# A change to a kernel

A Trainium2 kernel in raw Bass. Each change is traced through the code before it is run; then its result is given, and at the end why.

## The kernel

This version passes the check below. Parts that the changes do not touch are left out, as marked.

~~~python
from contextlib import ExitStack
import concourse.bass as bass
from concourse import mybir
F32 = mybir.dt.float32
I32 = mybir.dt.int32
U32 = mybir.dt.uint32
F32R = mybir.dt.float32r
BF16 = mybir.dt.bfloat16
ALU = mybir.AluOpType
ACT = mybir.ActivationFunctionType
AX = mybir.AxisListType
P = 128
# ... lines 13 to 15 left out
HEADS = 8
GROUPS = 2
REP = HEADS // GROUPS
LAT = 32
EXPERTS = 8
BLOCK = 2 * P
# ... lines 22 to 24 left out
class Item:
    def __init__(self, group, off, count, size=4):
        self.group, self.off, self.count, self.size = group, off, count, size
        self.parity, self.slot = off % 2, off % 4
    def shift(self, d):
        return Item(self.group, self.off + d, self.count, self.size)
    def pair_shift(self, d):
        return Item(self.group, self.off // 2 + d, self.count // 2, self.size // 2)
    def exists(self):
        return not isinstance(self.group, int) or 0 <= self.size * self.group + self.off < self.count
    def n(self, per, k=0):
        return self.group * (self.size * per) + (self.off * per + k) if per else k
    def uses(self, per=16, ring=2):
        return self.group * (self.size // ring * per) + (self.off // ring + 1) * per
def wait(eng, sem, value):
    if not isinstance(value, int) or value > 0:
        eng.wait_ge(sem, value)
# ... lines 42 to 45 left out
def in_fours(eng, count, step, before=1, after=1, first=1):
    for i in range(-before, 4 * first):
        step(Item(0, i, count))
    if first < count // 4 - 1:
        with eng.Fori(first, count // 4 - 1) as j:
            for off in range(4):
                step(Item(j, off, count))
    for i in range(count - 4, count + after):
        step(Item(0, i, count))
def build(nc, x, wq, wk_down, wv_down, wk_up, wv_up, wo, g1, be1, mix_w, mix_b, g2, be2, router_w, w1, b1, w2, b2, out):
    NB, T, D = x.shape
    F = w1.shape[2]
    FT = F // P
    QT = T // P
    assert D == P and QT == 2 and NB % 8 == 0 and FT == 4
    TILES = NB * QT
    SCALE = float(P) ** -0.5
    HB = HEADS
    x_t = x.rearrange("b (t p) d -> b p t d", p=P)
    pair_t = out.rearrange("b t d -> (b t) d").rearrange("(n t p) d -> n p t d", n=NB // 2, p=P)
    TOKENS = NB * T
    REGION = TOKENS + BLOCK
    BLOCKS = 2 * TOKENS // BLOCK + EXPERTS
    SPARE = EXPERTS * REGION
    assert BLOCKS % 4 == 0
    queue_d = nc.dram_tensor("queue_scratch", [SPARE + EXPERTS * BLOCK, ROW], F32).ap()
# ... lines 72 to 78 stand in the diff
            return ctx.enter_context(nc.semaphore(name))
        bank = [ctx.enter_context(nc.psum_tensor(f"bank{i}", [P, 512], F32)) for i in range(8)]
        SC, PT, YL, PA, PC = bank[0:2], bank[2], bank[3], bank[4:6], bank[6:8]
        ident = sb("ident", [P, P])
        ident_bf = sb("ident_bf", [P, P], BF16)
# ... lines 84 to 97 stand in the diff
        wkv_lo = sb("wkv_lo", [P, GROUPS, 4, LAT], F32R)
        wvo = sb("wvo", [P, GROUPS, P])
        vecT = sb("vecT", [P, 36])
        mix_sb = sb("mix_sb", [P, P])
        mixb_bc = sb("mixb_bc", [P, P])
        m1 = sb("m1", [P, P])
        c1 = sb("c1", [P, P])
        rw_sb = sb("rw_sb", [P, EXPERTS])
# ... lines 106 to 112 stand in the diff
        ones_bf = sb("ones_bf", [P, P], BF16)
        pad_rows = sb("pad_rows", [P, 2, ROW])
# ... lines 115 to 120 stand in the diff
        xT_lo = sb("xT_lo", [P, T], F32R, part=attention)
        qs = sb("qs", [P, 2, HEADS, T], F32R, part=attention)
        ks = sb("ks", [P, 2, GROUPS, T], F32R, part=attention)
        vT = sb("vT", [P, GROUPS, T], part=attention)
        v_sb = sb("v_sb", [P, 2, QT, GROUPS, LAT], part=attention)
        negm = sb("negm", [P, 2, QT, HEADS], part=attention)
# ... lines 127 to 134 stand in the diff
        st1 = sb("st1", [P, QT, 6], part=attention)
        mv1 = sb("mv1", [P, QT, 2], part=attention)
        ve1 = sb("ve1", [P, QT], part=attention)
        r1 = sb("r1", [P, QT], part=attention)
        u1 = sb("u1", [P, 3, QT], part=attention)
        rr1 = sb("rr1", [P, QT], part=attention)
# ... lines 141 to 176 left out
        steps_of = sb("steps_of", [P, TOKENS // BLOCK], part=attention)
        block_no = sb("block_no", [P, BLOCKS], part=attention)
        region = sb("region", [P, EXPERTS], part=attention)
        amount = sb("amount", [P, EXPERTS], part=attention)
        filled = sb("filled", [P, EXPERTS, TOKENS // BLOCK], part=attention)
# ... lines 182 to 184 left out
        past = sb("past", [P, BLOCKS, EXPERTS], part=attention)
        past_n = sb("past_n", [P, BLOCKS, EXPERTS], part=attention)
        block_expert = sb("block_expert", [P, BLOCKS], part=attention)
        block_start = sb("block_start", [P, BLOCKS], part=attention)
        block_row = sb("block_row", [P, BLOCKS], part=attention)
# ... lines 190 to 197 stand in the diff
        gate_b = sb("gate_b", [P, 2, 2])
        dest = sb("dest", [P, 4, 2], U32)
        yb = sb("yb", [P, 4, 2, D])
        yv = sb("yv", [P, 2, 2, RT, D])
        acc1 = sb("acc1", [P, RT, D])
# ... lines 203 to 205 left out
        ve3 = sb("ve3", [P, RT])
        r3 = sb("r3", [P, 2, RT])
        mr3 = sb("mr3", [P, RT])
        nb3 = sb("nb3", [P, 2, RT])
        o_sb = sb("o_sb", [P, 2, RT, D])
# ... lines 211 to 218 stand in the diff
        xb_in = [S[f"xb_in{i}"] for i in range(4)]
        y_sent = [S[f"y_sent{i}"] for i in range(4)]
        yv_in = [S["yv_in0"], S["yv_in1"]]
        o_out = [S["o_out0"], S["o_out1"]]
        w_in = [S[f"w_in{i}"] for i in range(5)]
        const_ready, set_pe, set_act, set_dve = (S[n] for n in "const_ready set_pe set_act set_dve".split())
        s1_pe, s1_act, s1_dve = S["s1_pe"], S["s1_act"], S["s1_dve"]
        sc_done, max_done, exp_done, pt_done, pv_done = (S[n] for n in "sc_done max_done exp_done pt_done pv_done".split())
        pt_act, pt_dve = S["pt_act"], S["pt_dve"]
        a_pe, a_act, a_dve, a_pool = (S[n] for n in "a_pe a_act a_dve a_pool".split())
        b_pe, b_act, b_dve, b_pool = (S[n] for n in "b_pe b_act b_dve b_pool".split())
        r_pe, r_act, r_dve, r_pool = (S[n] for n in "r_pe r_act r_dve r_pool".split())
# ... lines 231 to 237 stand in the diff
        S1 = 7
        A_PE, A_ACT, A_DVE, A_POOL = 3, 2, 7, 9
        B_PE, B_ACT, B_DVE, B_POOL = 3, 2, 9, 4
        R_DVE = 30
# ... lines 242 to 248 stand in the diff
            if h in ACT_HEADS:
                wait(eng, pt_act, b.n(NA, sum(k <= h for k in ACT_HEADS)))
            else:
                wait(eng, pt_dve, b.n(ND, sum(k <= h and k not in ACT_HEADS for k in range(HEADS))))
        def lag(b, h, d):
            return b.shift((h - d) // HEADS), (h - d) % HEADS
        block = ctx.enter_context(nc.Block())
        @block.sync
        def _(sp):
            sp.dma_start(wq_sb[:], wq.rearrange("d (h k) -> d h k", h=HEADS)).then_inc(w_in[0], 16)
            sp.dma_start(up_sb[:, 0, :], wk_up).then_inc(w_in[0], 16)
            sp.dma_start(up_sb[:, 1, :], wv_up).then_inc(w_in[0], 16)
            sp.dma_start(wkv_sb[:, 0], wk_down.rearrange("d (g l) -> d g l", g=GROUPS)).then_inc(w_in[0], 16)
            sp.dma_start(wkv_sb[:, 1], wv_down.rearrange("d (g l) -> d g l", g=GROUPS)).then_inc(w_in[0], 16)
            sp.dma_start(wo_sb[:], wo.rearrange("(h k) d -> k h d", h=HEADS)).then_inc(w_in[1], 16)
            sp.dma_start(vec_sb[0:32, :], b1.rearrange("e (f p) -> (e f) p", p=P)).then_inc(w_in[2], 16)
            for n, v in enumerate((g1, be1, g2, be2)):
                sp.dma_start(vec_sb[32 + n:33 + n, :], v.rearrange("(a d) -> a d", a=1)).then_inc(w_in[2], 16)
# ... lines 267 to 275 stand in the diff
                    wait(sp, s1_pe, c.n(S1, 1 - 2 * S1))
                    sp.dma_start(xq[:, p], x_t[dyn(c)]).then_inc(xq_in[p], 16)
                c, p = i, i.parity
# ... lines 279 to 284 stand in the diff
            for n in range(EXPERTS):
                sp.dma_start(queue_d[SPARE + n * BLOCK:SPARE + (n + 1) * BLOCK, :].rearrange("(m p) d -> p m d", p=P),
                             pad_rows[:]).then_inc(pads_sent, 16)
            in_fours(sp, NB, step, **LAG)
            sp.wait_ge(plan_dve, 1)
            for e in range(EXPERTS):
                end = sp.value_load(pads_i[0:1, e:e + 1], min_val=0, max_val=SPARE - BLOCK)
                sp.dma_start(queue_d[bass.ds(end, BLOCK), :].rearrange("(m p) d -> p m d", p=P),
                             pad_rows[:]).then_inc(pads_sent, 16)
            sp.wait_ge(pads_sent, 2 * EXPERTS * 16)
            for p in range(2):
                sp.wait_ge(queued[p], QUEUED * NB // 4)
            sp.wait_ge(plan_dve, PLAN)
            def step(i):
                c, p = i, i.slot
                if c.exists():
                    row = sp.value_load(rows_i[0:1, bass.ds(c.n(1), 1)], min_val=0, max_val=SPARE + (EXPERTS - 1) * BLOCK)
                    wait_apart(sp, t_done, c.n(1, -3), S["apart_sp"])
                    wait_apart(sp, dest_done, c.n(5, -15), S["apart_sp"])
# ... lines 304 to 306 left out
            for p in range(4):
                sp.wait_ge(y_sent[p], 32 * BLOCKS // 4)
            def step(i):
                c, p = i.shift(1), i.shift(1).parity
                if c.exists():
                    wait(sp, fin_dve, c.n(FIN, 2 - 2 * FIN))
                    for k in range(2):
                        sp.dma_start(yv[:, p, k], y_t[c.n(1)][:, k]).then_inc(yv_in[p], 16)
                c, p = i.shift(-1), i.shift(-1).parity
                if c.exists():
                    wait(sp, fin_act, c.n(RT, RT))
                    sp.dma_start(pair_t[c.n(1)], o_sb[:, p]).then_inc(o_out[p], 16)
            in_fours(sp, NB // 2, step, before=2, after=1)
            for p in range(2):
                sp.wait_ge(o_out[p], 16 * NB // 4)
        @block.gpsimd
        def _(pool):
# ... lines 324 to 352 left out
            def wait(eng, sem, value):
                wait_apart(eng, sem, value, S["apart_pool"])
            def fetch(q):
# ... lines 356 to 363 left out
                pool.tensor_copy(stage[:, q.parity], rows_all[:, bass.ds(q.n(RT), RT), :]).then_inc(r_pool, 1)
# ... lines 365 to 375 left out
            def step(i):
# ... lines 377 to 381 left out
                if c.exists():
                    wait(pool, b_dve, c.n(B_DVE, 6))
                    pool.tensor_scalar(ve2[:], mv2[:, :, 1], EPS, None, ALU.add, ALU.bypass).then_inc(b_pool, 1)
                    wait(pool, b_pool, c.n(B_POOL, 1))
                    pool.tensor_tensor(r2[:], ve2[:], half_neg[:, 0:QT], ALU.pow).then_inc(b_pool, 1)
                    pool.tensor_tensor(x12[:, bass.ds(c.n(QT), QT), :], x1[:], x2[:], ALU.add).then_inc(b_pool, 1)
                    wait(pool, b_dve, c.n(B_DVE, 8))
                    pool.tensor_copy(rows_all[:, bass.ds(c.n(QT), QT), 0:D], z2[:]).then_inc(b_pool, 1)
                enqueue(q, range(0, 3) if even else range(6, 8))
                c = i.shift(-1)
                if c.exists():
                    wait(pool, a_dve, c.n(A_DVE, 7))
                    pool.tensor_scalar(ve1[:], mv1[:, :, 1], EPS, None, ALU.add, ALU.bypass).then_inc(a_pool, 1)
# ... lines 395 to 397 left out
                    pool.tensor_tensor(x1[:], a_sb[:], mv1[:, :, 0].unsqueeze(2).broadcast_to([P, QT, D]),
                                       ALU.subtract).then_inc(a_pool, 1)
                    wait(pool, a_pool, c.n(A_POOL, 3))
                    pool.tensor_tensor(x1[:], x1[:], r1[:].unsqueeze(2).broadcast_to([P, QT, D]),
                                       ALU.mult).then_inc(a_pool, 1)
                    wait(pool, a_pool, c.n(A_POOL, 4))
                    pool.tensor_tensor(x1c[:], x1[:], c1[:].unsqueeze(1).broadcast_to([P, QT, D]),
                                       ALU.add).then_inc(a_pool, 1)
                    pool.tensor_tensor(u1[:, 0], mv1[:, :, 1], r1[:], ALU.mult).then_inc(a_pool, 1)
                    wait(pool, a_pool, c.n(A_POOL, 6))
                    pool.tensor_tensor(u1[:, 1], u1[:, 0], r1[:], ALU.mult).then_inc(a_pool, 1)
                    wait(pool, a_pool, c.n(A_POOL, 7))
                    pool.tensor_scalar(u1[:, 2], u1[:, 1], EPS, None, ALU.add, ALU.bypass).then_inc(a_pool, 1)
# ... lines 411 to 415 left out
            def step(i):
                c, p = i, i.slot
                if c.exists():
                    wait(pool, y_scaled, c.n(2, 2))
                    wait(pool, dest_done, c.n(5, 5))
# ... lines 421 to 426 left out
            def step(i):
                c, p = i, i.parity
                if c.exists():
                    wait(pool, fin_dve, c.n(FIN, FIN))
                    wait(pool, fin_act, c.n(RT, -RT))
                    pool.tensor_scalar(ve3[:], mv3[:, p, :, 1], EPS, None, ALU.add, ALU.bypass).then_inc(fin_pool, 1)
                    wait(pool, fin_pool, c.n(4, 1))
                    pool.tensor_tensor(r3[:, p], ve3[:], half_neg[:], ALU.pow).then_inc(fin_pool, 1)
                    wait(pool, fin_pool, c.n(4, 2))
                    pool.tensor_tensor(mr3[:], mv3[:, p, :, 0], r3[:, p], ALU.mult).then_inc(fin_pool, 1)
                    wait(pool, fin_pool, c.n(4, 3))
                    pool.tensor_scalar(nb3[:, p], mr3[:], -1.0, None, ALU.mult, ALU.bypass).then_inc(fin_pool, 1)
            in_fours(pool, NB // 2, step, before=0, after=0)
        @block.tensor
        def _(pe):
            mm = nc.tensor.matmul
            tr = nc.tensor.transpose
            pe.wait_ge(w_in[0], 80)
            pe.wait_ge(const_ready, CONSTS)
            for n in range(2):
                ins = tr(bank[0][:, n * LAT:(n + 1) * LAT], up_sb[:, n, :], ident[0:LAT, 0:LAT])
            ins.then_inc(set_pe, 1)
            for h in range(HEADS):
                ins = tr(bank[1 + h // 4][:, (h % 4) * P:(h % 4 + 1) * P], wq_sb[:, h, :], ident[:])
            ins.then_inc(set_pe, 1)
            pe.wait_ge(w_in[2], 16 * 8)
            tr(bank[3][:, 0:36], vec_sb[:], ident[0:36, 0:36]).then_inc(set_pe, 1)
            pe.wait_ge(set_act, 2)
            for h in range(HEADS):
                ins = mm(bank[4][:, h * LAT:(h + 1) * LAT], wqT[:, h, :], upT[:, 0, :], start=True, stop=True)
            ins.then_inc(set_pe, 1)
            pe.wait_ge(w_in[1], 16)
            for h in range(HEADS):
                g, r = divmod(h, REP)
                ins = mm(bank[5][LAT * r:LAT * (r + 1), g * P:(g + 1) * P], upT[:, 1, :], wo_sb[:, h, :],
                         start=True, stop=True)
            ins.then_inc(set_pe, 1)
# ... lines 464 to 475 stand in the diff
                g, p, bk = h // REP, b.parity, SC[h % 2]
                if h == 0:
                    wait(pe, s1_dve, b.n(S1, 2))
                if h % 2 == 0:
                    wait(pe, s1_act, b.n(S1, 4 + h // 2))
                    wait(pe, s1_dve, b.n(S1, 3 + h // 2))
                wait(pe, exp_done, b.n(HB, h - 1))
                for t in range(QT):
                    mm(bk[:, t * T:(t + 1) * T], qs[0:96, p, h, t * P:(t + 1) * P], ks[0:96, p, g, :],
                       start=True, stop=False, skip_group_check=True)
                    ins = mm(bk[:, t * T + t * P:t * T + (t + 1) * P], ident_bf[:], mask_bf[:],
                             start=False, stop=True, skip_group_check=True)
                ins.then_inc(sc_done, 1)
            def transpose_probs(b, h):
                wait(pe, exp_done, b.n(HB, h + 1))
                copied(pe, *lag(b, h, 1))
                for n in range(3):
                    ins = tr(PT[:, n * P:(n + 1) * P], probs[:, h % 4, n * P:(n + 1) * P], ident[:])
                ins.then_inc(pt_done, 1)
            def values(b, h):
# ... lines 496 to 498 left out
                if h == 0:
                    wait(pe, s1_dve, b.n(S1, 7))
# ... lines 501 to 507 left out
            def s1(c, slot):
# ... lines 509 to 512 left out
                wait(pe, s1_dve, c.n(S1, k - 1))
# ... lines 514 to 517 left out
                elif k == 6:
                    wait_apart(pe, s1_act, c.n(S1, 3), S["apart_pe"])
                    for t in range(QT):
                        for g in range(GROUPS):
                            o = (t * GROUPS + g) * LAT
                            ins = tr(pa[:, o:o + LAT], vT[96:128, g, t * P:(t + 1) * P], ident[96:128, 96:128])
                else:
                    hi, lo = (wkv_hi, wkv_lo) if k == 1 else (wq_hi, wq_lo)
                    rows = 4 * LAT if k == 1 else 3 * LAT
                    if k == 3:
                        wait(pe, s1_act, c.n(S1, 3))
                    wait(pe, s1_dve, c.n(S1, 1))
                    for n in range(2):
                        j = n if k == 1 else 2 * (k - 2) + n
                        o = pa[0:rows, n * T:(n + 1) * T]
                        w_hi, w_lo = (w[:, j].rearrange("p r l -> p (r l)") for w in (hi, lo))
                        mm(o, w_hi, xT_hi[:], start=True, stop=False)
# ... lines 535 to 540 stand in the diff
                    for t in range(QT):
                        ins = tr(PC[0][:, t * P:(t + 1) * P], x1[:, t], ident[:])
                    ins.then_inc(a_pe, 1)
            def after(b, slot):
                c = b.shift(-1)
                if c.exists() and slot == 1:
# ... lines 547 to 553 left out
                if c.exists() and slot == 4:
                    wait(pe, a_dve, c.n(A_DVE, 2))
                    for t in range(QT):
                        for g in range(GROUPS):
                            ins = mm(PC[0][:, t * P:(t + 1) * P], ylT[:, g, t * P:(t + 1) * P], wvo[:, g, :],
# ... lines 559 to 568 left out
                if q.exists() and b.parity == 1 and slot == 3:
                    wait(pe, r_dve, q.n(R_DVE, 17))
                    wait(pe, b_dve, b.shift(-2).n(B_DVE, 2) if b.shift(-2).exists() else 0)
# ... lines 572 to 574 left out
                    mm(PC[1][:, n:2 * n], ones_bf[:], hot, start=True, stop=True).then_inc(r_pe, 1)
# ... lines 576 to 583 left out
                if c.exists() and slot == 6:
                    wait(pe, b_act, c.n(B_ACT, 2))
                    for t in range(QT):
                        ins = mm(PC[1][:, t * EXPERTS:(t + 1) * EXPERTS], z2T[:, t * P:(t + 1) * P], rg[:],
                                 start=True, stop=True)
                    ins.then_inc(b_pe, 1)
            def step(b):
                for h in range(HEADS):
# ... lines 592 to 595 left out
                    if bb.exists():
                        values(bb, hh)
                    s1(b.shift(1), h)
                    after(b, h)
                    bb, hh = lag(b, h, 2)
                    if bb.exists():
# ... lines 602 to 608 stand in the diff
                return eng.value_load(experts_i[0:1, bass.ds(c.n(1), 1)], min_val=0, max_val=EXPERTS - 1)
# ... lines 610 to 633 stand in the diff
                    for f in range(FT):
                        ins = mm(bank[4 + p][:, m * P:(m + 1) * P], hT[:, p, f, m * P:(m + 1) * P],
                                 w2_sb[:, bass.ds(e, 1), f, :].rearrange("p e d -> p (e d)"),
# ... lines 637 to 649 stand in the diff
            act.wait_ge(set_pe, 1)
            cp(upT[:].rearrange("p n l -> p (n l)"), bank[0][:, 0:2 * LAT]).then_inc(set_act, 1)
            act.wait_ge(set_pe, 2)
            cp(wqT[:, 0:4].rearrange("p h k -> p (h k)"), bank[1][:])
            cp(wqT[:, 4:8].rearrange("p h k -> p (h k)"), bank[2][:]).then_inc(set_act, 1)
            act.wait_ge(set_pe, 5)
            cp(wvo[:].rearrange("p g k -> p (g k)"), bank[5][:, 0:2 * P]).then_inc(set_act, 1)
            act.wait_ge(set_dve, SET_DVE)
            def exps(b, h):
# ... lines 659 to 661 left out
                for t in range(QT):
                    ins = nc.scalar.activation(probs[:, h % 4, t * P:(t + 1 + t) * P], bk[:, t * T:t * T + (t + 1) * P],
                                               ACT.Exp, bias=negm[:, p, t, h:h + 1], accum_out=sums[:, p, t, h:h + 1])
                ins.then_inc(exp_done, 1)
            def copy_probs(b, h):
                if h in ACT_HEADS:
                    wait(act, pt_done, b.n(HB, h + 1))
                    wait(act, pv_done, b.n(HB, h - 3))
                    cp(probsT[:, h % 4, :], PT[:, 0:3 * P]).then_inc(pt_act, 1)
            def s1(c, slot):
# ... lines 672 to 677 left out
                wait(act, s1_pe, c.n(S1, k + 1))
                if k == 0:
                    cp(xT_hi[:], pa[:, 0:T]).then_inc(s1_act, 1)
                elif k == 1:
                    cp(ks[0:96, p].rearrange("p g t -> p (g t)"), pa[0:96, :]).then_inc(s1_act, 1)
                else:
                    j = 2 * (k - 2)
                    cp(qs[0:96, p, j:j + 2].rearrange("p h t -> p (h t)"), pa[0:96, :]).then_inc(s1_act, 1)
            def s1_v(c, slot):
                if c.exists() and slot == PROJECT_SLOTS[1]:
                    pa = PA[(c.parity + 1) % 2]
                    cp(vT[96:128].rearrange("p g t -> p (g t)"), pa[96:128, :]).then_inc(s1_act, 1)
            def after(b, slot):
                c = b.shift(-2)
                if c.exists() and slot == 0:
                    wait(act, a_pe, c.n(A_PE, 3))
                    cp(x1T[:], PC[0][:, 0:T]).then_inc(b_act, 1)
                c = b.shift(-1)
                if c.exists() and slot == 0:
                    wait(act, a_dve, c.n(A_DVE, 1))
                    cp(recb[:], recips[:].unsqueeze(3).broadcast_to([P, QT, HEADS, LAT])).then_inc(a_act, 1)
                if c.exists() and slot == 2:
                    wait(act, a_pe, c.n(A_PE, 1))
                    cp(rs_sb[:].rearrange("p g t -> p (g t)"), PC[0][:, :]).then_inc(a_act, 1)
                c = b.shift(-2)
                if c.exists() and slot == 5:
                    wait(act, b_pe, c.n(B_PE, 2))
                    cp(z2T[:], PC[1][:, 0:T]).then_inc(b_act, 1)
# ... lines 706 to 709 left out
            def step(b):
                for h in range(HEADS):
                    bb, hh = lag(b, h, 1)
                    s1(bb.shift(1), hh)
                    b3, h3 = lag(b, h, 3)
                    if b3.exists():
                        copy_probs(b3, h3)
                    if b.exists():
                        exps(b, h)
# ... lines 719 to 730 stand in the diff
                        if f % 2 == 0:
                            wait(act, up_done, c.n(2, f // 2 + 1))
                        if f == 0:
# ... lines 734 to 741 stand in the diff
                    wait(act, fin_pool, c.n(4, 4))
                    wait(act, o_out[p], c.uses() - 16)
                    for t in range(RT):
                        nc.scalar.activation(o_sb[:, p, t], acc[:, p, t], ACT.Identity, bias=nb3[:, p, t:t + 1],
                                             scale=r3[:, p, t:t + 1]).then_inc(fin_act, 1)
            in_fours(act, NB // 2, step, before=0, after=0)
        @block.vector
        def _(dve):
            v = nc.vector
            links = [0]
            def link(ins):
                links[0] += 1
                ins.then_inc(set_dve, 1)
                dve.wait_ge(set_dve, links[0])
            dve.wait_ge(const_ready, CONSTS)
            dve.wait_ge(set_pe, 3)
            link(v.tensor_copy(vecT[:], bank[3][:, 0:36]))
            link(v.tensor_tensor(mix_sb[:], mix_sb[:], ident[:], ALU.add))
            link(v.tensor_scalar(m1[:], mix_sb[:], vecT[:, 32:33], None, ALU.mult))
            link(v.tensor_scalar(rg[:], rw_sb[:], vecT[:, 34:35], None, ALU.mult))
            link(v.memset(bcol[:], 1.0))
            link(v.tensor_scalar(bcol[:, 0, :], bcol[:, 0, :], vecT[:, 33:34], None, ALU.mult))
            link(v.tensor_scalar(bcol[:, 1, :], bcol[:, 1, :], vecT[:, 35:36], None, ALU.mult))
            link(v.tensor_copy(wkv_hi[:, :, 0:3, :], wkv_sb[:, 0].unsqueeze(2).broadcast_to([P, GROUPS, 3, LAT])))
            v.tensor_copy(wkv_hi[:, :, 3, :], wkv_sb[:, 1])
            link(v.tensor_tensor(wkv_lo[:, :, 0:3, :], wkv_sb[:, 0].unsqueeze(2).broadcast_to([P, GROUPS, 3, LAT]),
                                 wkv_hi[:, :, 0:3, :], ALU.subtract))
            link(v.tensor_tensor(wkv_lo[:, :, 3, :], wkv_sb[:, 1], wkv_hi[:, :, 3, :], ALU.subtract))
            dve.wait_ge(set_pe, 4)
            link(v.tensor_scalar(absq[:].rearrange("p h l -> p (h l)"), bank[4][:, 0:HEADS * LAT], SCALE, None, ALU.mult))
            link(v.tensor_copy(wq_hi[:], absq[:].unsqueeze(2).broadcast_to([P, HEADS, 3, LAT])))
            link(v.tensor_tensor(wq_lo[:], absq[:].unsqueeze(2).broadcast_to([P, HEADS, 3, LAT]), wq_hi[:], ALU.subtract))
# ... lines 774 to 783 stand in the diff
            def maxes(b, h):
                p, bk = b.parity, SC[h % 2]
                wait(dve, sc_done, b.n(HB, h + 1))
                for t in range(QT):
                    ins = v.tensor_reduce(negm[:, p, t, h:h + 1], bk[:, t * T:t * T + (t + 1) * P], axis=AX.X,
                                          op=ALU.max, negate=True)
                ins.then_inc(max_done, 1)
            def copy_probs(b, h):
                if h not in ACT_HEADS:
                    wait(dve, pt_done, b.n(HB, h + 1))
                    wait(dve, pv_done, b.n(HB, h - 3))
                    v.tensor_copy(probsT[:, h % 4, :], PT[:, 0:3 * P]).then_inc(pt_dve, 1)
            def s1(c, slot):
# ... lines 797 to 799 left out
                p, pa = c.parity, PA[(c.parity + k) % 2]
                if k == 0:
                    wait(dve, s1_act, c.n(S1, 1))
                    ins = v.tensor_tensor(xT_lo[:], pa[:, 0:T], xT_hi[:], ALU.subtract)
                elif k == 1:
                    wait(dve, s1_act, c.n(S1, 2))
                    low = ks[64:96, p].rearrange("p g t -> p (g t)")
                    ins = v.tensor_tensor(low, pa[64:96, :], low, ALU.subtract)
                elif k == 6:
                    wait(dve, s1_pe, c.n(S1, 7))
                    ins = v.tensor_copy(v_sb[:, p].rearrange("p t g l -> p (t g l)"), pa[:, 0:QT * GROUPS * LAT])
                else:
                    wait(dve, s1_act, c.n(S1, k + 2))
                    j = 2 * (k - 2)
                    low = qs[32:64, p, j:j + 2].rearrange("p h t -> p (h t)")
                    ins = v.tensor_tensor(low, pa[32:64, :], low, ALU.subtract)
                ins.then_inc(s1_dve, 1)
            def latents(b, slot):
                c = b.shift(-1)
                if c.exists() and slot == 3:
                    wait(dve, a_act, c.n(A_ACT, 2))
                    wait(dve, pv_done, c.n(HB, HEADS))
                    v.tensor_tensor(ylT[:].rearrange("p g t -> p (g t)"), YL[:, :],
                                    rs_sb[:].rearrange("p g t -> p (g t)"), ALU.mult).then_inc(a_dve, 1)
            def stats(src, st, mv, done, value, between=lambda: None):
# ... lines 825 to 829 left out
                wait_apart(dve, done, value(2), S["apart_dve"])
                for t in range(QT):
                    v.bn_aggr(mv[:, t], st[:, t]).then_inc(done, 1)
            def after(b, slot, between):
                c = b.shift(-1)
                if c.exists() and slot == 0:
                    wait(dve, exp_done, c.n(HB, HEADS))
                    v.reciprocal(recips[:], sums[:, c.parity]).then_inc(a_dve, 1)
                if c.exists() and slot == 5:
                    wait(dve, a_pe, c.n(A_PE, 2))
                    wait(dve, xr_in[c.parity], c.uses())
                    v.tensor_tensor(a_sb[:], PC[0][:, 0:T].rearrange("p (t d) -> p t d", t=QT), xr[:, c.parity],
                                    ALU.add).then_inc(a_dve, 1)
                    stats(a_sb, st1, mv1, a_dve, lambda k: c.n(A_DVE, 3 + k), between)
                c = b.shift(-2)
                if c.exists() and slot == 2:
# ... lines 846 to 848 left out
                    for t in range(QT):
                        v.scalar_tensor_tensor(x2[:, t], PC[1][:, t * P:(t + 1) * P], rr1[:, t:t + 1], x1c[:, t],
                                               ALU.mult, ALU.add).then_inc(b_dve, 1)
                    stats(x2, st2, mv2, b_dve, lambda k: c.n(B_DVE, 2 + k), between)
                if c.exists() and slot == 3:
                    wait(dve, b_pool, c.n(B_POOL, 2))
                    for t in range(QT):
                        v.tensor_scalar(z2[:, t], x2[:, t], mv2[:, t, 0:1], r2[:, t:t + 1],
                                        ALU.subtract, ALU.mult).then_inc(b_dve, 1)
                if c.exists() and slot == 7:
                    wait(dve, b_pe, c.n(B_PE, 3))
                    v.tensor_tensor(logits[:, c.parity],
                                    PC[1][:, 0:QT * EXPERTS].rearrange("p (t e) -> p t e", t=QT),
                                    rb[:].unsqueeze(1).broadcast_to([P, QT, EXPERTS]), ALU.add).then_inc(b_dve, 1)
# ... lines 863 to 904 left out
            def route(b, k):
# ... lines 906 to 909 left out
                if k == 0:
                    wait(dve, b_dve, b.shift(-4 - b.parity).shift(1).n(B_DVE, B_DVE))
# ... lines 912 to 919 left out
            def step(b):
# ... lines 921 to 944 left out
            def plan(ins):
                planned[0] += 1
                ins.then_inc(plan_dve, 1)
                dve.wait_ge(plan_dve, planned[0])
            dve.wait_ge(r_dve, R_DVE * NB // 2)
            plan(v.tensor_copy(pads_i[:], base[0:1, :]))
            plan(v.scalar_tensor_tensor(amount[:], region[:], -1.0, base[:], ALU.mult, ALU.add))
            many = [P, EXPERTS, TOKENS // BLOCK]
            plan(v.tensor_tensor(filled[:], amount[:].unsqueeze(2).broadcast_to(many),
                                 steps_of[:].unsqueeze(1).broadcast_to(many), ALU.is_gt))
            plan(v.tensor_reduce(n_blocks[:], filled[:], axis=AX.X, op=ALU.add))
            plan(v.tensor_tensor_scan(ends[:], ones8[:], n_blocks[:], 0.0, ALU.mult, ALU.add))
            many = [P, BLOCKS, EXPERTS]
            plan(v.tensor_tensor(past[:], block_no[:].unsqueeze(2).broadcast_to(many),
                                 ends[:].unsqueeze(1).broadcast_to(many), ALU.is_ge))
            plan(v.tensor_tensor(past_n[:], past[:], n_blocks[:].unsqueeze(1).broadcast_to(many), ALU.mult))
            plan(v.tensor_reduce(block_expert[:], past[:], axis=AX.X, op=ALU.add))
            plan(v.tensor_reduce(block_start[:], past_n[:], axis=AX.X, op=ALU.add))
            plan(v.tensor_tensor(block_row[:], block_no[:], block_start[:], ALU.subtract))
            plan(v.tensor_scalar(block_row[:], block_row[:], float(BLOCK), None, ALU.mult))
            plan(v.scalar_tensor_tensor(block_row[:], block_expert[:], float(REGION), block_row[:], ALU.mult, ALU.add))
            plan(v.tensor_copy(rows_i[:], block_row[0:1, :]))
# ... lines 967 to 983 stand in the diff
                    wait(dve, xb_in[p], c.uses(ring=4))
                    wait(dve, dest_done, c.n(5))
                    v.tensor_scalar(other[:], first, expert, float(TOKENS), ALU.not_equal, ALU.mult).then_inc(dest_done, 1)
                    v.scalar_tensor_tensor(gate_if[:, 0], first, expert, xb[:, p, :, D + 2],
                                           ALU.is_equal, ALU.mult).then_inc(dest_done, 1)
                    v.scalar_tensor_tensor(gate_if[:, 1], first, expert, xb[:, p, :, D + 3],
                                           ALU.not_equal, ALU.mult).then_inc(dest_done, 1)
                    wait(dve, dest_done, c.n(5, 3))
# ... lines 992 to 997 stand in the diff
                    wait(dve, down_done, c.n(1, 1))
                    wait(dve, y_sent[c.slot], c.uses(32, ring=4) - 32)
                    v.tensor_tensor(yb[:, c.slot],
                                    bank[4 + p][:, 0:2 * D].rearrange("p (m d) -> p m d", m=2),
                                    b2_bc[:, bass.ds(e, 1), :].broadcast_to([P, 2, D]),
                                    ALU.add).then_inc(y_read, 1)
                    wait(dve, y_read, c.n(1, 1))
# ... lines 1005 to 1011 stand in the diff
                    return
                wait(dve, yv_in[p], c.uses(32))
                wait(dve, fin_dve, c.n(FIN, -1))
                v.tensor_tensor(acc1[:], yv[:, p, 0], x12[:, bass.ds(c.n(RT), RT), :], ALU.add).then_inc(fin_dve, 1)
                wait(dve, fin_act, c.n(RT, -RT))
                wait(dve, fin_dve, c.n(FIN, 1))
                v.tensor_tensor(acc[:, p], acc1[:], yv[:, p, 1], ALU.add).then_inc(fin_dve, 1)
                wait(dve, fin_dve, c.n(FIN, 2))
                for t in range(RT):
                    v.bn_stats(st3[:, t], acc[:, p, t]).then_inc(fin_dve, 1)
                wait_apart(dve, fin_dve, c.n(FIN, 2 + RT), S["apart_dve"])
                for t in range(RT):
                    v.bn_aggr(mv3[:, p, t], st3[:, t]).then_inc(fin_dve, 1)
            in_fours(dve, NB // 2, step, before=0, after=0)
# ... lines 1026 to 1043 left out
~~~

## The check

Each version is built for the chip and then run in the instruction-level simulator with its race detector on. The run must end, and the outputs must be finite and agree with the reference within bounds. A version can fail by a data race, a semaphore race, a deadlock, NaN or inf, wrong values, a read of memory that it has not written, or a refusal by the build. The simulator fills memory that was never written with NaN and refuses most reads of bytes that still belong to an earlier tile.

## Change 1, to the kernel above

~~~diff
--- before.py
+++ after.py
@@ -72,7 +72,7 @@
     y_d = nc.dram_tensor("y_scratch", [2 * TOKENS, D], F32).ap()
     y_t = y_d.rearrange("(k n t p) d -> n p k t d", k=2, n=NB // 2, p=P)
     with ExitStack() as ctx:
-        stay, attention = ctx.enter_context(ExitStack()), ExitStack()
+        stay, attention, setup = ctx.enter_context(ExitStack()), ExitStack(), ExitStack()
         def sb(name, shape, dt=F32, part=None):
             return (part or stay).enter_context(nc.sbuf_tensor(name, shape, dt))
         def sem(name):
@@ -84,14 +84,10 @@
         mask_bf = sb("mask_bf", [P, P], BF16)
         half_neg = sb("half_neg", [P, 2 * QT])
         iota_down = sb("iota_down", [P, EXPERTS])
-        wq_sb = sb("wq_sb", [P, HEADS, P])
-        wo_sb = sb("wo_sb", [P, HEADS, P])
         wkv_sb = sb("wkv_sb", [P, 2, GROUPS, LAT])
         up_sb = sb("up_sb", [LAT, 2, P])
         vec_sb = sb("vec_sb", [36, P])
         upT = sb("upT", [P, 2, LAT])
-        wqT = sb("wqT", [P, HEADS, P])
-        absq = sb("absq", [P, HEADS, LAT])
         wq_hi = sb("wq_hi", [P, HEADS, 3, LAT], F32R)
         wq_lo = sb("wq_lo", [P, HEADS, 3, LAT], F32R)
         wkv_hi = sb("wkv_hi", [P, GROUPS, 4, LAT], F32R)
@@ -106,7 +102,9 @@
         rg = sb("rg", [P, EXPERTS])
         rb = sb("rb", [P, EXPERTS])
         bcol = sb("bcol", [P, 2, P])
-        w1_sb = sb("w1_sb", [P, EXPERTS, F + FT])
+        w1_sb = sb("w1_sb", [P, EXPERTS, F])
+        w1_hi = sb("w1_hi", [P, EXPERTS, F], F32R)
+        b1_sb = sb("b1_sb", [P, EXPERTS, FT])
         w2_sb = sb("w2_sb", [P, EXPERTS, FT, D])
         b2_bc = sb("b2_bc", [P, EXPERTS, D])
         earlier = sb("earlier", [P, P], BF16)
@@ -115,6 +113,13 @@
         x12 = sb("x12", [P, TILES, D])
         rows_i = sb("rows_i", [1, BLOCKS], I32)
         experts_i = sb("experts_i", [1, BLOCKS], I32)
+        absq = sb("absq", [P, HEADS, LAT])
+        wq_sb = sb("wq_sb", [P, HEADS, P], part=setup)
+        wo_sb = sb("wo_sb", [P, HEADS, P], part=setup)
+        wqT = sb("wqT", [P, HEADS, P], part=setup)
+        setup.close()
+        probs = sb("probs", [P, 4, 3 * P], part=attention)
+        probsT = sb("probsT", [P, 4, 3 * P], part=attention)
         xq = sb("xq", [P, 2, QT, D], part=attention)
         xr = sb("xr", [P, 2, QT, D], part=attention)
         xT_hi = sb("xT_hi", [P, T], F32R, part=attention)
@@ -127,8 +132,6 @@
         sums = sb("sums", [P, 2, QT, HEADS], part=attention)
         recips = sb("recips", [P, QT, HEADS], part=attention)
         recb = sb("recb", [P, QT, HEADS, LAT], part=attention)
-        probs = sb("probs", [P, 4, 3 * P], part=attention)
-        probsT = sb("probsT", [P, 4, 3 * P], part=attention)
         rs_sb = sb("rs_sb", [P, GROUPS, T], part=attention)
         ylT = sb("ylT", [P, GROUPS, T], part=attention)
         a_sb = sb("a_sb", [P, QT, D], part=attention)
@@ -190,8 +193,10 @@
         pads_i = sb("pads_i", [1, EXPERTS], I32, part=attention)
         attention.close()
         xb = sb("xb", [P, 4, 2, ROW])
-        zT = sb("zT", [P, 2, BLOCK])
-        w1_cur = sb("w1_cur", [P, 2, F + FT])
+        zT_hi = sb("zT_hi", [P, 2, BLOCK], F32R)
+        w1_cur = sb("w1_cur", [P, 2, 2, F], F32R)
+        b1_cur = sb("b1_cur", [P, 2, FT])
+        zT_lo = sb("zT_lo", [P, 2, BLOCK], F32R)
         hT = sb("hT", [P, 2, FT, BLOCK])
         other = sb("other", [P, 2])
         gate_if = sb("gate_if", [P, 2, 2])
@@ -211,8 +216,10 @@
         names = ("w_in0 w_in1 w_in2 w_in3 w_in4 const_ready set_pe set_act set_dve xq_in0 xq_in1 xr_in0 xr_in1 "
                  "s1_pe s1_act s1_dve sc_done max_done exp_done pt_done pt_act pt_dve pv_done "
                  "a_pe a_act a_dve a_pool b_pe b_act b_dve b_pool r_pe r_act r_dve r_pool queued0 queued1 pads_sent "
-                 "plan_dve apart_pool apart_pe apart_dve apart_sp xb_in0 xb_in1 xb_in2 xb_in3 t_done zt_done w1_moved up_done silu_done "
-                 "down_done y_read y_scaled dest_done y_sent0 y_sent1 y_sent2 y_sent3 yv_in0 yv_in1 fin_dve fin_pool fin_act o_out0 o_out1").split()
+                 "plan_dve fold_pe fold_act fold_dve apart_pool apart_pe apart_dve apart_sp "
+                 "xb_in0 xb_in1 xb_in2 xb_in3 t_done zt_done zt_lo_done w1_moved w1_hi_moved up_done silu_done "
+                 "down_done y_read y_scaled dest_done y_sent0 y_sent1 y_sent2 y_sent3 "
+                 "yv_in0 yv_in1 fin_dve fin_pool fin_act o_out0 o_out1").split()
         S = {n: sem(n) for n in names}
         xq_in = [S["xq_in0"], S["xq_in1"]]
         xr_in = [S["xr_in0"], S["xr_in1"]]
@@ -231,7 +238,8 @@
         queued, pads_sent, plan_dve = [S["queued0"], S["queued1"]], S["pads_sent"], S["plan_dve"]
         t_done, zt_done, w1_moved, up_done = (S[n] for n in "t_done zt_done w1_moved up_done".split())
         silu_done, down_done, y_read, dest_done = (S[n] for n in "silu_done down_done y_read dest_done".split())
-        y_scaled = S["y_scaled"]
+        y_scaled, zt_lo_done, w1_hi_moved = S["y_scaled"], S["zt_lo_done"], S["w1_hi_moved"]
+        fold_pe, fold_act, fold_dve = S["fold_pe"], S["fold_act"], S["fold_dve"]
         fin_dve, fin_pool, fin_act = (S[n] for n in "fin_dve fin_pool fin_act".split())
         NA = len(ACT_HEADS)
         ND = HEADS - NA
@@ -242,7 +250,7 @@
         FIN = 2 + 2 * RT
         QUEUED = 16 * 2 * RT
         PLAN = 15
-        SET_DVE = 17
+        SET_DVE = 16
         CONSTS = 19
         LAG = dict(after=6, first=2)
         def copied(eng, b, h):
@@ -267,9 +275,6 @@
             sp.dma_start(mix_sb[:], mix_w).then_inc(w_in[2], 16)
             sp.dma_start(mixb_bc[:], mix_b.partition_broadcast(P)).then_inc(w_in[2], 16)
             sp.dma_start(rw_sb[:], router_w).then_inc(w_in[2], 16)
-            sp.dma_start(w1_sb[:, :, 0:F], w1.rearrange("e d f -> d e f")).then_inc(w_in[3], 16)
-            sp.dma_start(w2_sb[:], w2.rearrange("e (f p) d -> p e f d", p=P)).then_inc(w_in[4], 16)
-            sp.dma_start(b2_bc[:], b2.partition_broadcast(P)).then_inc(w_in[4], 16)
             def step(i):
                 c, p = i.shift(1), i.shift(1).parity
                 if c.exists():
@@ -279,6 +284,10 @@
                 if c.exists():
                     wait(sp, a_dve, c.n(A_DVE, 3 - 2 * A_DVE))
                     sp.dma_start(xr[:, p], x_t[dyn(c)]).then_inc(xr_in[p], 16)
+                if isinstance(i.group, int) and i.off == 2:
+                    sp.dma_start(w1_sb[:], w1.rearrange("e d f -> d e f")).then_inc(w_in[3], 16)
+                    sp.dma_start(w2_sb[:], w2.rearrange("e (f p) d -> p e f d", p=P)).then_inc(w_in[4], 16)
+                    sp.dma_start(b2_bc[:], b2.partition_broadcast(P)).then_inc(w_in[4], 16)
             def dyn(c):
                 return c.n(1)
             sp.wait_ge(const_ready, CONSTS)
@@ -464,12 +473,6 @@
             pe.wait_ge(set_dve, 8)
             mm(bank[6][:, 0:P], bcol[:, 0, :], mix_sb[:], start=True, stop=True)
             mm(bank[6][:, P:P + EXPERTS], bcol[:, 1, :], rw_sb[:], start=True, stop=True).then_inc(set_pe, 1)
-            pe.wait_ge(w_in[3], 16)
-            for e in range(EXPERTS):
-                for f in range(FT):
-                    ins = mm(bank[7][:, e * FT + f:e * FT + f + 1], w1_sb[:, e, f * P:(f + 1) * P], vecT[:, 35:36],
-                             start=True, stop=True)
-            ins.then_inc(set_pe, 1)
             pe.wait_ge(set_act, 3)
             pe.wait_ge(set_dve, SET_DVE)
             def scores(b, h):
@@ -535,6 +538,16 @@
                         mm(o, w_hi, xT_lo[:], start=False, stop=False)
                         ins = mm(o, w_lo, xT_hi[:], start=False, stop=True)
                 ins.then_inc(s1_pe, 1)
+            def fold_b1(part):
+                if part == 0:
+                    pe.wait_ge(w_in[3], 16)
+                    pe.wait_ge(s1_act, S1 * NB)
+                    pe.wait_ge(s1_dve, S1 * NB)
+                for k in range(2 * part, min(2 * part + 2, EXPERTS * FT)):
+                    e, f = divmod(k, FT)
+                    ins = mm(PA[0][:, k:k + 1], w1_sb[:, e, f * P:(f + 1) * P], vecT[:, 35:36], start=True, stop=True)
+                    if k == EXPERTS * FT - 1:
+                        ins.then_inc(fold_pe, 1)
             def x1_to_columns(c):
                 if c.exists():
                     wait(pe, a_pool, c.n(A_POOL, 4))
@@ -602,7 +615,10 @@
                         transpose_probs(bb, hh)
                     if h == 7:
                         x1_to_columns(b.shift(-1))
+                    if isinstance(b.group, int) and b.off >= NB:
+                        fold_b1((b.off - NB) * HEADS + h)
             in_fours(pe, NB, step, **LAG)
+            pe.wait_ge(fold_dve, EXPERTS + 1)
             pe.wait_ge(w_in[4], 32)
             pe.wait_ge(plan_dve, PLAN)
             def expert_of(eng, c):
@@ -610,24 +626,26 @@
             def rows_to_columns(c):
                 p = c.parity
                 wait(pe, xb_in[c.slot], c.uses(ring=4))
-                wait(pe, zt_done, c.n(1, -1))
+                wait(pe, zt_lo_done, c.n(1, -1))
                 for m in range(2):
                     ins = tr(bank[6 + p][:, m * P:(m + 1) * P], xb[:, c.slot, m, 0:D], ident[:])
                 ins.then_inc(t_done, 1)
             def up(c):
                 p = c.parity
-                wait(pe, zt_done, c.n(1, 1))
-                wait(pe, w1_moved, c.n(1, 1))
+                wait(pe, w1_hi_moved, c.n(1, 1))
+                wait(pe, zt_lo_done, c.n(1, 1))
                 for f in range(FT):
                     if f % 2 == 0:
                         wait(pe, silu_done, c.n(FT, f + 2 - 2 * FT))
-                    ins = mm(bank[2 * p + f // 2][:, (f % 2) * BLOCK:(f % 2 + 1) * BLOCK], w1_cur[:, p, f * P:(f + 1) * P],
-                             zT[:, p], start=True, stop=True)
+                    o = bank[2 * p + f // 2][:, (f % 2) * BLOCK:(f % 2 + 1) * BLOCK]
+                    hi, lo = (w1_cur[:, p, n, f * P:(f + 1) * P] for n in range(2))
+                    mm(o, hi, zT_hi[:, p], start=True, stop=False)
+                    mm(o, hi, zT_lo[:, p], start=False, stop=False)
+                    ins = mm(o, lo, zT_hi[:, p], start=False, stop=True)
                     if f % 2:
                         ins.then_inc(up_done, 1)
-            def down(c):
+            def down(c, e):
                 p = c.parity
-                e = expert_of(pe, c)
                 wait(pe, silu_done, c.n(FT, FT))
                 wait(pe, y_read, c.n(1, -1))
                 for m in range(2):
@@ -637,13 +655,15 @@
                                  start=f == 0, stop=f == FT - 1)
                 ins.then_inc(down_done, 1)
             def step(i):
-                if i.shift(1).exists():
-                    rows_to_columns(i.shift(1))
+                before = i.shift(-1)
+                e = expert_of(pe, before) if before.exists() else None
                 if i.exists():
                     up(i)
-                if i.shift(-1).exists():
-                    down(i.shift(-1))
-            in_fours(pe, BLOCKS, step, before=1, after=1)
+                if i.shift(2).exists():
+                    rows_to_columns(i.shift(2))
+                if before.exists():
+                    down(before, e)
+            in_fours(pe, BLOCKS, step, before=2, after=1)
         @block.scalar
         def _(act):
             cp = nc.scalar.copy
@@ -719,12 +739,13 @@
                     s1_v(bb.shift(1), hh)
                     after(b, h)
             in_fours(act, NB, step, **LAG)
+            act.wait_ge(w_in[3], 16)
+            for e in range(EXPERTS):
+                nc.scalar.activation(w1_hi[:, e], w1_sb[:, e], ACT.Copy, scale=vecT[:, 34:35]).then_inc(fold_act, 1)
+            act.wait_ge(fold_act, EXPERTS)
+            act.wait_ge(fold_dve, EXPERTS + 1)
+            act.wait_ge(plan_dve, PLAN)
             def step(i):
-                c, p = i.shift(1), i.shift(1).parity
-                if c.exists():
-                    wait(act, t_done, c.n(1, 1))
-                    wait(act, up_done, c.n(2, -2))
-                    cp(zT[:, p], bank[6 + p][:, 0:BLOCK]).then_inc(zt_done, 1)
                 c, p = i, i.parity
                 if c.exists():
                     for f in range(FT):
@@ -734,8 +755,15 @@
                             wait(act, down_done, c.n(1, -1))
                         nc.scalar.activation(hT[:, p, f, :],
                                              bank[2 * p + f // 2][:, (f % 2) * BLOCK:(f % 2 + 1) * BLOCK],
-                                             ACT.Silu, bias=w1_cur[:, p, F + f:F + f + 1]).then_inc(silu_done, 1)
-            in_fours(act, BLOCKS, step, before=1, after=0)
+                                             ACT.Silu, bias=b1_cur[:, p, f:f + 1]).then_inc(silu_done, 1)
+                c, p = i.shift(2), i.shift(2).parity
+                if c.exists():
+                    e = act.value_load(experts_i[0:1, bass.ds(c.n(1), 1)], min_val=0, max_val=EXPERTS - 1)
+                    wait(act, t_done, c.n(1, 1))
+                    wait(act, up_done, c.n(2, -2))
+                    cp(zT_hi[:, p], bank[6 + p][:, 0:BLOCK]).then_inc(zt_done, 1)
+                    cp(w1_cur[:, p, 0], w1_hi[:, bass.ds(e, 1), :].rearrange("p e f -> p (e f)")).then_inc(w1_hi_moved, 1)
+            in_fours(act, BLOCKS, step, before=2, after=0)
             def step(i):
                 c, p = i, i.parity
                 if c.exists():
@@ -774,10 +802,6 @@
             dve.wait_ge(set_pe, 6)
             v.tensor_tensor(c1[:], bank[6][:, 0:P], mixb_bc[:], ALU.add)
             link(v.tensor_copy(rb[:], bank[6][:, P:P + EXPERTS]))
-            dve.wait_ge(set_pe, 7)
-            v.tensor_tensor(w1_sb[:, :, F:F + FT], bank[7][:, 0:32].rearrange("p (e f) -> p e f", f=FT),
-                            vecT[:, 0:32].rearrange("p (e f) -> p e f", f=FT), ALU.add)
-            link(v.tensor_scalar(w1_sb[:, :, 0:F], w1_sb[:, :, 0:F], vecT[:, 34:35], None, ALU.mult))
             link(v.memset(keep[:, :, 0:1], 0.0))
             link(v.tensor_copy(base[:], region[:]))
             assert links[0] == SET_DVE, links[0]
@@ -967,17 +991,18 @@
             plan(v.tensor_scalar(block_expert[:], block_expert[:], float(EXPERTS - 1), None, ALU.min))
             plan(v.tensor_copy(experts_i[:], block_expert[0:1, :]))
             assert planned[0] == PLAN
+            dve.wait_ge(fold_pe, 1)
+            dve.wait_ge(fold_act, EXPERTS)
+            v.tensor_tensor(b1_sb[:], PA[0][:, 0:EXPERTS * FT].rearrange("p (e f) -> p e f", f=FT),
+                            vecT[:, 0:32].rearrange("p (e f) -> p e f", f=FT), ALU.add).then_inc(fold_dve, 1)
+            for e in range(EXPERTS):
+                v.scalar_tensor_tensor(w1_sb[:, e], w1_sb[:, e], vecT[:, 34:35], w1_hi[:, e],
+                                       ALU.mult, ALU.subtract).then_inc(fold_dve, 1)
+            dve.wait_ge(fold_dve, EXPERTS + 1)
             dve.wait_ge(w_in[4], 32)
             def expert_of(c):
                 return dve.value_load(experts_i[0:1, bass.ds(c.n(1), 1)], min_val=0, max_val=EXPERTS - 1)
             def step(i):
-                c, p = i.shift(1), i.shift(1).parity
-                if c.exists():
-                    e = expert_of(c)
-                    wait(dve, up_done, c.n(2, -2))
-                    wait(dve, silu_done, c.n(FT, -FT))
-                    v.tensor_copy(w1_cur[:, p], w1_sb[:, bass.ds(e, 1), :].rearrange("p e f -> p (e f)")
-                                  ).then_inc(w1_moved, 1)
                 c, p = i, i.slot
                 if c.exists():
                     first, expert = xb[:, p, :, D + 1], block_expert[:, bass.ds(c.n(1), 1)]
@@ -992,6 +1017,18 @@
                     wait(dve, y_sent[p], c.uses(32, ring=4) - 32)
                     v.tensor_tensor(dest[:, p], other[:], xb[:, p, :, D], ALU.add).then_inc(dest_done, 1)
                     v.tensor_tensor(gate_b[:, c.parity], gate_if[:, 0], gate_if[:, 1], ALU.add).then_inc(dest_done, 1)
+                c, p = i.shift(2), i.shift(2).parity
+                if c.exists():
+                    e = expert_of(c)
+                    wait(dve, up_done, c.n(2, -2))
+                    wait(dve, silu_done, c.n(FT, -FT))
+                    v.tensor_copy(w1_cur[:, p, 1], w1_sb[:, bass.ds(e, 1), :].rearrange("p e f -> p (e f)")
+                                  ).then_inc(w1_moved, 1)
+                    v.tensor_copy(b1_cur[:, p], b1_sb[:, bass.ds(e, 1), :].rearrange("p e f -> p (e f)")
+                                  ).then_inc(w1_moved, 1)
+                    wait(dve, zt_done, c.n(1, 1))
+                    v.tensor_tensor(zT_lo[:, p], bank[6 + p][:, 0:BLOCK], zT_hi[:, p], ALU.subtract
+                                    ).then_inc(zt_lo_done, 1)
                 c, p = i.shift(-1), i.shift(-1).parity
                 if c.exists():
                     e = expert_of(c)
@@ -1005,7 +1042,7 @@
                     for m in range(2):
                         v.tensor_scalar(yb[:, c.slot, m], yb[:, c.slot, m], gate_b[:, p, m:m + 1], None,
                                         ALU.mult).then_inc(y_scaled, 1)
-            in_fours(dve, BLOCKS, step, before=1, after=1)
+            in_fours(dve, BLOCKS, step, before=2, after=1)
             def step(i):
                 c, p = i, i.parity
                 if not c.exists():
~~~

### Trace

1. Hunks in order.
   - The `setup` stack is added. `wq_sb`, `wo_sb`, `wqT` move into it and it closes before `probs` and `probsT`, now the first `attention` tensors. `absq` stays.
   - `w1_sb` shrinks to F columns. `w1_hi` (F32R) and `b1_sb` are new.
   - `zT` becomes `zT_hi`/`zT_lo`, `w1_cur` gains a hi/lo axis, and `b1_cur` is new.
   - Semaphores `fold_pe/act/dve`, `zt_lo_done`, `w1_hi_moved` are added. `SET_DVE` goes 17→16.
   - The w1, w2, b2 loads move to SP's attention step with `i.off == 2`.
   - The b1 fold moves from bank 7 in setup to `fold_b1` on `PA[0]` (bank 4).
   - PE's expert loop transposes two blocks ahead, and `up` becomes three F32R matmuls.
   - ACT makes `w1_hi`, `zT_hi` and the hi half of `w1_cur`. DVE makes the residuals, `b1_cur` and `zT_lo`.

2. Setup counts. One `link` (the w1 scale) is removed, so 17−1 = 16 matches the assert. The removed `dve.wait_ge(set_pe, 7)` goes with the removed seventh `set_pe` increment; the printed waits are for 1 to 6. PE's `wait_ge(set_dve, 8)` counts links that precede the removal, so it is unchanged.

3. Do `probs`/`probsT` overwrite live setup data? The three setup tensors are 8·128·4 = 4096 B each, 12288 in all. `probs` and `probsT` are 4·384·4 = 6144 each, also 12288, so `xq`, which SP loads without a wait on its first trips, starts just past them. ACT writes `probs` in `exps` after its own `act.wait_ge(set_pe, 5)`; by then PE has read `wq_sb` (2), `wqT` (4) and `wo_sb` (5). `probsT` is written after `pt_done`, which comes later on PE. The overlay is ordered.

4. Phase-two tensors lie over attention from the same base, yet `block_expert` (attention) is still read in the expert loop. Does the 6144 B growth reach it? Taking ROW near D+4 and RT = 4, `xb` is about 4224, `zT_hi` 2048, `w1_cur` 8192, `b1_cur` 32, `zT_lo` 2048, `hT` 8192, the small ones 72, `yb` 4096, `yv` 8192, `acc1` 2048, the hidden `acc` 4096 and statistics about 250, `o_sb` 4096: about 47.6 KB. The attention prefix is 12288 (probs pair), 4096 (`xq`, `xr`), 2048 (`xT`), 16384 (`qs`), 4096 (`ks`), 2048, 1024, 128, 128, 64, 2048 (`recb`), 4096 (`rs_sb`, `ylT`), 1024 (`a_sb`) = 49472 before many more tensors that precede `block_expert`. It is not reached. ROW and the hidden shapes are estimates.

5. First phase-two writers: SP, ACT, PE and DVE all pass `plan_dve` = 15 (or are DVE itself). The plan follows all routing; DVE's `latents` waited for `pv_done`, and its `a_sb` add consumed `xr`. Thus old readers of `probs`, `probsT`, `xq`, `xr`, `xT` and `qs` have ended.

6. Space. Permanent growth is +16384 +128 −128 −12288 = +4096 B per partition. NB and the hidden tensors are not printed, so no total can be formed.

7. Late load. SP's range is −1…7, then the loop, then NB−4 on; `off == 2` with an int group occurs once. No earlier instruction touches `w1_sb`. PE and ACT wait `w_in[3]` ≥ 16; PE and DVE wait `w_in[4]` ≥ 32, the full sum of its two loads.

8. Fold. Parts run from (off−NB)·8+h = 0 at step NB; parts 0–15 cover k = 0…31, and later ranges are empty. `fold_pe` rises at k = 31, in step NB+1. Is bank 4 free? Part 0 waits `s1_act` and `s1_dve` for S1·NB; each block gives seven on both (k = 0, 1, four q, v). `PA` is shown in use only by s1. The last s1 on ACT and the last on DVE do not depend on the fold, so no cycle forms. Each column is a complete `start`/`stop` matmul, so a cleared bank loses no partial sum: the Trainium skill's PSUM page says `first_mm` clears bits, not data.

9. DVE reads bank 4 after `fold_pe`, and PE's first `down` into it follows `fold_dve` ≥ 9. DVE overwrites `w1_sb` in place; its raw readers are PE (`fold_pe` 1) and ACT (`fold_act` 8), both awaited. The residual is (w1·g2) − w1_hi, and the bias comes from raw w1 times be2 plus b1: the algebra agrees. ACT waits its own `fold_act` 8 before copying `w1_hi`.

10. Legality. F32R operands are written as F32R tensors by ACT or DVE, and each matmul pairs F32R with F32R. `zT_lo` takes one PSUM and one SBUF input on DVE. `ACT.Copy` takes a per-partition scale, an operand form ACTIVATE has. `experts_i` on ACT is read after `plan_dve` 15.

11. First trips. i=−2: PE transposes block 0; ACT writes `zT_hi[0]` and hi weights (`up_done` ≥ −2, skipped); DVE writes lo weights, bias, then after `zt_done` ≥ 1 `zT_lo[0]`. i=−1: block 1, with PE needing `zt_lo_done` ≥ 1. i=0: `up(0)` needs `w1_hi_moved` 1 and `zt_lo_done` 1, both met.

12. Does `up` lack a wait for the lo weights, since nobody waits on `w1_moved`? DVE issues the two copies before the `zT_lo` subtract carrying `zt_lo_done`. The Trainium skill's TensorE page calls the DVE queue strict FIFO, and these instructions run one after another through one pipe, so the later increment stands for the earlier writes. ACT's bias read of `b1_cur` follows through `up_done`.

13. Reuse, middle trip c = i+2. `zT_hi` and hi weights: `up_done` ≥ 2c−2, so up(c−2) has ended. DVE's earlier read of `zT_hi` for c−2: PE transposes c only at `zt_lo_done` ≥ c, and ACT waits `t_done` ≥ c+1, so it is covered. `b1_cur`: `silu_done` ≥ 4(c−1) covers c−2. Bank 6+p: ACT reads, DVE reads after `zt_done`, and PE rewrites after `zt_lo_done`; no two meet.

14. Up banks: for f even, `silu_done` ≥ 4c+f−6 frees both halves of c−2. The second half's `start` comes after the first half's group closed.

15. Deadlock at step i? PE does up(i), then transpose(i+2) needing `zt_lo` of i+1 from DVE step i−1; ACT does silu(i), then copies i+2; DVE does dest(i), then waits up(i), silu(i), `zt_done`(i+2), then needs down(i−1), last in PE's step. SP loads i+2 into one of four slots after `t_done` and `dest_done` of i−2. All edges point backward. On the last trip, i = BLOCKS runs only down and y of BLOCKS−1; after=0 suffices on ACT.

16. Weighing: no printed access is left unordered and counts agree. The riskiest new access is the `zT_hi` rewrite while DVE may still read it, closed by `wait(pe, zt_lo_done, c.n(1, -1))` before `t_done`. The unseen risk is the 4 KiB of space. The forecast is a pass.

Verdict before the run: it passes the check (chance of passing: 79 in 100).

### Result

The version passed the check.

## Why change 1 passed

A near version failed with a data race:

~~~text
RaceCondition: Single-core race (core 0)
WRITE(absq) without proper synchronization with prior op WRITE(xq) that updates xq_in0 to 16, but this WRITE only waited on xq_in0 >= 0. The prior op is SDMA packets on HWDGE queue of SP (qSPDynamicHW) engines 0,1,2,3,4,5,6,7,8,9,10,11,12,13,14,15 (#22 on engine 0).
Prior Instruction I-75 :  SP DMACopy out=[dt.float32@xq_set:[[512, 128], [128, 2], [1, 128]]] in=[dt.float32@in_L0_attn_x_set:[[128, 128], [16384, 2], [1, 128]]] queue=qSPDynamicHW mode=Copy oob_is_err=True cce_op=AluOpType.bypass single_packet=False ant_dge_precooked=True  update:S[xq_in0]+=16
[cut]
~~~

From that version to this one:

~~~diff
--- before.py
+++ after.py
@@ -114,8 +114,8 @@
         rows_i = sb("rows_i", [1, BLOCKS], I32)
         experts_i = sb("experts_i", [1, BLOCKS], I32)
+        absq = sb("absq", [P, HEADS, LAT])
         wq_sb = sb("wq_sb", [P, HEADS, P], part=setup)
         wo_sb = sb("wo_sb", [P, HEADS, P], part=setup)
         wqT = sb("wqT", [P, HEADS, P], part=setup)
-        absq = sb("absq", [P, HEADS, LAT], part=setup)
         setup.close()
         probs = sb("probs", [P, 4, 3 * P], part=attention)
~~~

The easiest place to break was the new overlay. `wq_sb`, `wo_sb` and `wqT` are 4096 B each per partition, 12288 B together. `setup.close()` hands that space to the attention tensors, and `probs` plus `probsT` (6144 B each) fill exactly it. So `xq` begins just past the setup bytes.

This matters because SP's first two `xq` loads are held only by `sp.wait_ge(const_ready, CONSTS)`, which DVE also passes before its setup work: `wait(sp, s1_pe, c.n(S1, 1 - 2 * S1))` gives −13 for block 0 and −6 for block 1, both skipped.

The near version also put `absq` (1024 B) in `setup`, at 12288 to 13312. That is `xq[:, 0]`, the half that raises `xq_in0`. Its message names this pair: the write of `absq` "only waited on xq_in0 >= 0" after SP's DMA write of `xq`. The deciding line is `absq = sb("absq", [P, HEADS, LAT])`, without `part=setup`; it makes `absq` permanent.

The three remaining tensors are safe: ACT passes `act.wait_ge(set_pe, 5)` before any `exps`, by when PE has read `wq_sb`, `wqT` and `wo_sb`, and `probsT` is copied only after `pt_done`.

The rule, from the message and the code's layout, is that two writers of shared bytes on different engines need a wait between them.

The trace in hindsight. The forecast was right. Step 3 decided it: it sized both sides at 12288 B and saw that the unwaited `xq` starts "just past them".

- Step 11, "PE needing `zt_lo_done` ≥ 1" for block 1: `c.n(1, -1)` is 0 there, so the wait is skipped; 1 first applies to block 2.
- Step 13, "PE transposes c only at `zt_lo_done` ≥ c": the value is c−1, which still covers block c−2.
- Step 15, "needing `zt_lo` of i+1 from DVE step i−1": for block i+2 the value is i+1, so block i, from DVE step i−2.

Steps 4 and 6 rested on left-out shapes; the build settles that the space fits. Step 12's FIFO inference passed the race detector; the chip was not run.

To carry over. When setup tensors are closed so that later tensors reuse their bytes, add up the offsets on both sides and check, for each tensor that lands on them, whether its first writer waits for the last setup access. A prefetch whose first waits are negative gets no such order from them.
